# A change to a kernel

A Trainium2 kernel in raw Bass. Each change is traced through the code before it is run; then its result is given, and at the end why.

## The inputs

The reference program's inputs, by name, type and shape:

~~~text
x: float32 [2, 512, 256]
ctx_1024: float32 [2, 1024, 256]
mask_1x1xSxS2_ik0: int32 [1, 1, 512, 1024]
mask_BxSxS2_bk0: bool [2, 512, 1024]
L0_xattn_Wq: float32 [256, 256]
L0_xattn_bq: float32 [256]
L0_xattn_Wk: float32 [256, 256]
L0_xattn_bk: float32 [256]
L0_xattn_Wv: float32 [256, 256]
L0_xattn_bv: float32 [256]
L0_xattn_Wo: float32 [256, 256]
L0_xattn_bo: float32 [256]
L0_ffn_w_red: float32 [256, 16]
L0_ffn_wg: float32 [8, 16]
L0_ffn_W1: float32 [8, 256, 512]
L0_ffn_b1: float32 [8, 512]
L0_ffn_W2: float32 [8, 512, 256]
L0_ffn_b2: float32 [8, 256]
L1_xattn_Wq: float32 [256, 256]
L1_xattn_Wk: float32 [256, 256]
L1_xattn_Wv: float32 [256, 256]
L1_xattn_gq: float32 [256]
L1_xattn_bq: float32 [256]
L1_xattn_gk: float32 [256]
L1_xattn_bk: float32 [256]
L1_xattn_gv: float32 [256]
L1_xattn_bv: float32 [256]
L1_ffn_sg: float32 [704, 256]
L1_ffn_su: float32 [704, 256]
L1_ffn_sd: float32 [256, 704]
L1_ffn_rg: float32 [7, 704, 256]
L1_ffn_ru: float32 [7, 704, 256]
L1_ffn_rd: float32 [7, 256, 704]
L1_ffn_wr: float32 [7, 256]
L1_ffn_rb: float32 [7]
~~~

## The kernel

This version passes the check below. Parts that the changes do not touch are left out, as marked.

~~~python
from contextlib import ExitStack
import concourse.bass as bass
from concourse import mybir
F32 = mybir.dt.float32
BF16 = mybir.dt.bfloat16
I32 = mybir.dt.int32
U32 = mybir.dt.uint32
U8 = mybir.dt.uint8
ALU = mybir.AluOpType
ACT = mybir.ActivationFunctionType
AX = mybir.AxisListType.X
D = 256
H = 16
HD = 16
NB = 2
S = 512
SK = 1024
FK = 256
NT = NB * S // 128
VW = HD + 1
VT = H * VW + 16
E0, F0 = 8, 512
E1, F1 = 7, 704
# ... lines 24 to 30 left out
SLOT = 2 * 2 * F1 + NJ1 * D
# ... lines 32 to 35 left out
MAGIC = float(0x5F3759DF)
CONSTS = 14
class Steps:
    def __init__(self, sem, n=0):
        self.sem, self.n = sem, n
    def up(self):
        self.n += 1
        return self.sem, 1
    def now(self):
        return self.sem, self.n
def build(nc, A, out):
# ... lines 47 to 49 left out
    def sem(name):
        if name not in made:
            made[name] = ctx.enter_context(nc.semaphore(name))
        return made[name]
    def sb(name, shape, dt):
        return ctx.enter_context(nc.sbuf_tensor(name, shape, dt))
    X = sb("X", [128, NT, D], F32)
    XT = sb("XT", [128, 2, NT * 128], F32)
# ... lines 58 to 62 left out
    BC = sb("BC", [128, 2, D], F32)
# ... lines 64 to 66 left out
    VR = sb("VR", [128, 8 * VT], F32)
    VV = VR[:, :].rearrange("p (t v) -> p t v", v=VT)
# ... lines 69 to 77 left out
    W = sb("W", [128, 8 * SLOT], F32)
    a0 = 4 * SLOT
    QT = W[:, a0:a0 + 4096].rearrange("p (g n) -> p g n", g=NG)
    KT = W[:, a0 + 4096:a0 + 6144].rearrange("p (g n) -> p g n", g=NG)
    PX = [PR[:, :].rearrange("p (i n) -> p i n", i=8), W[:, a0 + 6144:a0 + 10240].rearrange("p (i n) -> p i n", i=8)]
    NM = W[:, a0 + 10240:a0 + 11264].rearrange("p (i q n) -> p i q n", i=2, q=4)
    RB = [W[:, o:o + 2048].rearrange("p (t c) -> p t c", c=32 * H) for o in (a0 + 7168, a0 + 14336)]
    RW = W[:, a0 + 16384:a0 + 17408].rearrange("p (t c) -> p t c", c=D)
    WH = W[:, 7168:9216].rearrange("p (i k n) -> p i k n", i=2, k=2)
    NV = W[:, a0 + 11264:a0 + 12288].rearrange("p (t c) -> p t c", c=D)
    mval0 = W[:, a0 + 11264:a0 + 11520]
    OB = W[:, a0 + 12288:a0 + 14336].rearrange("p (i q c) -> p i q c", i=2, c=D)
    OS = W[:, a0 + 16384:a0 + 17408].rearrange("p (i n) -> p i n", i=2)
    KTg = W[:, a0:a0 + 2048].rearrange("p (k n) -> p k n", k=2)
    QTg = W[:, a0 + 2048:a0 + 3072].rearrange("p (k n) -> p k n", k=2)
# ... lines 93 to 95 left out
    NRg = W[:, a0 + 7168:a0 + 8192].rearrange("p (t c) -> p t c", c=D)
    MIg = W[:, a0 + 8192:a0 + 9216].bitcast(I32)
    MUg = W[:, a0 + 8192:a0 + 8448].bitcast(U8)
    m0i = W[:, 0:4096].bitcast(I32).rearrange("p (q n) -> p q n", q=4)
# ... lines 100 to 106 stand in the diff
        mt.append(W[:, o + 512:o + 768])
    bsf = W[0:8, a0 + 14336:a0 + 15104]
    bsp = W[0:8, a0 + 15104:a0 + 16256].bitcast(BF16).rearrange("p (s n) -> p s n", s=3)
    Y2 = XT[:, :, :].rearrange("p k n -> p (k n)").rearrange("p (t c) -> p t c", c=D)
    ident = sb("ident", [128, 128], F32)
# ... lines 112 to 118 left out
    MV = sb("MV", [128, 16, 2], F32)
    ST = sb("ST", [128, 16, 6], F32)
    NW = sb("NW", [128, 5, 16], F32)
# ... lines 122 to 144 left out
    tei = sb("tei", [128, TILES1 + 1], I32)
    posf = sb("posf", [128, 2, NT], F32)
# ... lines 147 to 159 stand in the diff
    ys = nc.dram_tensor("scratch_y", [TILES1 * 128, D], F32).ap()
    x_v = A["x"].rearrange("(t p) c -> p t c", p=128)
# ... lines 162 to 170 left out
    LAYER0 = {"rows_dve": 4, "rows_act": 4, "rowsT_0": 2, "rowsT_1": 2, "rows_turned": 4, "logits_ps": 1, "logits": 1, "lg": 1,
# ... lines 172 to 178 stand in the diff
    STATS = {"x0_0": 1, "x0_1": 2, "rows0_0": 3, "rows0_1": 4, "keys1": 5, "vals1": 6, "x1_0": 7, "x1_1": 8, "q1_0": 9, "q1_1": 10,
             "rows1_0": 11, "rows1_1": 12}
    def at(l, name, n):
        return sem(name), l * LAYER0[name] + n
    def turn4(bank, rows, k):
        for t in range(4):
            m = pe.transpose(PS[:, bank, t * 128:(t + 1) * 128], rows[t][:, k * 128:(k + 1) * 128], ident[:, :])
        return m
# ... lines 187 to 199 left out
    def heads(rows):
        return rows.rearrange("p (h v) -> p h v", v=32)[:, :, 0:HD]
    def by_head(row):
        return row.rearrange("p (h d) -> p h d", d=HD)
    def half(bank, j):
        return PS[:, bank, (j % 2) * 256:(j % 2 + 1) * 256]
    def projected(bank, j, wi, src, c):
        for k in range(2):
            m = pe.matmul(half(bank, j), src[:, k, c:c + 128], WP[:, wi, k, :], start=(k == 0), stop=(k == 1))
        return m
    own = Steps(sem("dve_own"))
# ... lines 211 to 227 stand in the diff
            if come[i]:
                dve.wait_ge(*come[i])
            dve.bn_stats(ST[:, c0 + i, :], srcs[i]).then_inc(*v.up())
        dve.wait_ge(*v.now())
# ... lines 232 to 239 stand in the diff
        return act.activation(dst, src, ACT.Identity, bias=NW[:, 4, i:i + 1], scale=NW[:, 2, i:i + 1])
# ... lines 241 to 244 left out
    def load_rows(l):
        for i, n in enumerate(["bv", "bo"] if l == 0 else ["gv", "bv"]):
            sp.dma_start(BC[:, i, :], row_bc(A[f"L{l}_xattn_{n}"])).then_inc(sem("bc"), 16)
# ... lines 248 to 250 left out
                     A["L0_ffn_W1"][e].rearrange("(k p) n -> p k n", p=128)).then_inc(sem(f"w_{e}"), 16)
# ... lines 252 to 256 left out
        up = W[:, o:o + 4 * F1].rearrange("p (k w n) -> p k w n", k=2, w=2)
# ... lines 258 to 296 left out
        dve.scalar_tensor_tensor(kt, val, cols[:, 10, 0:1], kt, ALU.mult, ALU.add).then_inc(sem("masked"), 1)
# ... lines 298 to 312 left out
    def pool_start():
# ... lines 314 to 327 left out
        for dst, pattern, by in ((iota_e, [[1, 8]], 0), (iota_j, [[128, 8]], 0), (iota_t, [[1, TILES1]], 0), (rowe, [[0, 1]], 1)):
# ... lines 329 to 335 stand in the diff
            pool.tensor_tensor(bsf, bsf, bsp[:, s, :], ALU.subtract).then_inc(sem("bias_parts"), 1)
# ... lines 337 to 341 left out
        pool.dma_start(BS[:, :], bd.rearrange("s e n -> (s e) n")).then_inc(sem("bs"), 16)
# ... lines 343 to 352 stand in the diff
        act.wait_ge(sem("stats"), STATS["x0_0"])
        for i in (2, 3):
            normal_act(i, XN[:, i, :], X[:, i, :]).then_inc(sem("xn_act"), 1)
# ... lines 356 to 359 left out
        act.activation(XT[:, 0, 0:512], PS[:, 6, :], ACT.Copy).then_inc(sem("xt_0"), 1)
        for g in range(2, 4):
            keys_out(0, g, g)
        act.wait_ge(sem("stats"), STATS["x0_1"])
        for i in (6, 7):
            normal_act(i, XN[:, i, :], X[:, i, :]).then_inc(sem("xn_act"), 1)
# ... lines 366 to 380 left out
    def queries_out(l, b, g, bank):
        act.wait_ge(*at(l, "q_ps", 4 * b + g + 1))
        act.activation(QT[:, g, 512 * b:512 * b + 512], PS[:, bank, :], ACT.Identity, bias=cb[:, (0, 3)[l], g:g + 1],
                       scale=cols[:, 0, g:g + 1] if l == 0 else cb[:, 2, g:g + 1]).then_inc(sem("qt"), 1)
    def pe_start():
# ... lines 386 to 397 left out
        def queries(b, g):
# ... lines 399 to 404 left out
            projected_heads(bank, 1, g, XT[:, :, 512 * b:512 * b + 512]).then_inc(sem("q_ps"), 1)
# ... lines 406 to 409 left out
        keys(3)
# ... lines 411 to 416 stand in the diff
            if j % 2:
# ... lines 418 to 422 left out
        pe.wait_ge(*at(0, "qt", 4))
# ... lines 424 to 431 stand in the diff
        dve.tensor_tensor(cb[:, 0, :], cols[:, 4, :], cols[:, 0, :], ALU.mult).then_inc(*v.up())
# ... lines 433 to 438 left out
        dve.wait_ge(*v.now())
        dve.tensor_tensor(cb[:, 1, :], cb[:, 1, :], cols[:, 3, :], ALU.add).then_inc(sem("col_bias"), 1)
        settle(v, dve.memset(VR[:, 0:4 * VT], 1.0))
        for b in range(NB):
            tiles = range(4 * b, 4 * b + 4)
            statistics(v, [X[:, t, :] for t in tiles], [(sem(f"x{b}"), 16)] * 4, 4 * b).then_inc(sem("stats"), 1)
            dve.wait_ge(sem("stats"), STATS[f"x0_{b}"])
            for i in (4 * b, 4 * b + 1):
# ... lines 447 to 453 stand in the diff
                              half(4 + j // 2, j).rearrange("p (h d) -> p h d", d=HD),
                              BC[:, 0, :].rearrange("p (h d) -> p h d", d=HD), ALU.add).then_inc(sem("vals"), 1)
        dve.wait_ge(*at(0, "turned", 4))
        dve.tensor_copy(XT[:, 1, 512:1024], PS[:, 7, :]).then_inc(sem("xt_1"), 1)
# ... lines 458 to 460 left out
        for _ in range(2):
            settle(v, dve.tensor_scalar(junk[0:24, :], rowe[:, :], 8.0, -8.0, ALU.is_ge, ALU.mult))
            settle(v, dve.tensor_tensor(rowe[:, :], rowe[:, :], junk[0:24, :], ALU.add))
        dve.tensor_reduce(hm[:, :], ident[:, :].rearrange("p (h d) -> p h d", d=HD), AX, ALU.add).then_inc(*v.up())
        key_counts_dve(v, 0, 0, 4)
        dve.tensor_scalar(mval0, mc[0][:, 0, :], 0.0, -1.0e30, ALU.is_equal, ALU.mult).then_inc(*v.up())
# ... lines 467 to 487 stand in the diff
            b, g, u = s // 4, s % 4, 8 * s + i
            j, r = i % 4, 32 * (i % 4)
# ... lines 490 to 495 stand in the diff
                c = 512 * b + 128 * (2 * (i // 4) + q)
                m = pe.matmul(PS[:, u % 3, q * FK:(q + 1) * FK], QT[r:r + 32, g, c:c + 128],
                              KT[r:r + 32, g, b * FK:(b + 1) * FK], start=True, stop=True)
            m.then_inc(sem("m_full"), 1)
        def turn_max(s):
            nonlocal uses7
# ... lines 502 to 507 stand in the diff
            uses7 += 1
        def weights(s, i):
            b, g, u = s // 4, s % 4, 8 * s + i
            kb, r = i // 4, 32 * (i % 4)
            if i == 0:
                pe.wait_ge(*at(l, "free7", uses7))
            if u >= 3:
                pe.wait_ge(*at(l, "e_free", u - 2))
            pe.matmul(PS[:, 3 + u % 3, :], KT[r:r + 32, g, b * FK + kb * 128:b * FK + (kb + 1) * 128],
                      QT[r:r + 32, g, 512 * b:512 * (b + 1)], start=True, stop=True).then_inc(sem("e_full"), 1)
        def outputs(s):
            nonlocal uses6
            b, g = s // 4, s % 4
            if uses6:
                pe.wait_ge(*at(l, "free6", uses6))
            pe.wait_ge(*at(l, "e_free", 8 * s + 8))
            for kb in range(2):
                for j in range(4):
                    h = 4 * g + j
                    m = pe.matmul(PS[32 * j:32 * j + 32, 6, :], VV[:, 2 * b + kb, h * VW:h * VW + 32], PX[s % 2][:, 4 * kb + j, :],
                                  start=(kb == 0), stop=(kb == 1), skip_group_check=True)
            m.then_inc(sem("full6"), 1)
            uses6 += 1
            assert uses6 == out_use(l, s)
        def turn_out(s):
            nonlocal uses7
            pe.wait_ge(*at(l, "free6", uses6))
            pe.wait_ge(*at(l, "free7", uses7))
            for q in range(4):
                m = pe.transpose(PS[:, 7, q * 128:(q + 1) * 128], OS[:, s % 2, q * 128:(q + 1) * 128], ident[:, :])
            m.then_inc(sem("full7"), 1)
# ... lines 539 to 567 stand in the diff
            pe.wait_ge(*at(1, "qt", 4))
# ... lines 569 to 571 left out
        for s in range(8):
            more = s < 7
            if more:
# ... lines 575 to 598 stand in the diff
                scores(s + 1, 6)
# ... lines 600 to 620 stand in the diff
        front_turn(l, 1)
        front_logits(l, 1)
    def dve_attend(l, v):
        uses7 = 0
        def top(s, i):
            u = 8 * s + i
            dve.wait_ge(*at(l, "m_full", u + 1))
            q, c = 2 * (i // 4), 32 * (i % 4) + ROW_MAX
            dve.tensor_reduce(NM[:, s % 2, q:q + 2, c], PS[:, u % 3, :].rearrange("p (q n) -> p q n", q=2), AX, ALU.max
                              ).then_inc(sem("m_free"), 1)
        def add_max(s):
# ... lines 632 to 634 left out
            qt = QT[:, s % 4, 512 * (s // 4):512 * (s // 4) + 512]
            dve.tensor_tensor(qt, qt, PS[:, 7, :], ALU.add).then_inc(sem("free7"), 1)
        def divide(s):
            nonlocal uses7
            b, g = s // 4, s % 4
            uses7 += 1
            dve.wait_ge(*at(l, "full7", uses7))
            o = PS[:, 7, :].rearrange("p (q j v) -> p q j v", q=4, v=32)
            settle(v, dve.reciprocal(rlf[:, :, :], o[:, :, :, HD]))
# ... lines 644 to 650 stand in the diff
        def close_turn(b):
            nonlocal uses7
            uses7 += 1
# ... lines 654 to 708 stand in the diff
        else:
            close(1)
        front_rows(l, v, 1)
        front_take(l, 1)
    def act_attend(l):
        def weights(s, i):
            u = 8 * s + i
            act.wait_ge(*at(l, "e_full", u + 1))
            if s >= 2 and i == 0:
                act.wait_ge(*at(l, "full6", out_use(l, s - 2)))
# ... lines 719 to 767 stand in the diff
            pe.wait_ge(*at(1, "xn_act", 2 * b + 2))
            for k in range(2):
                if b:
                    pe.wait_ge(*at(1, f"xt_{k}", 1))
                turn4(6 + k, [XN[:, 4 * b + j, :] for j in range(4)], k).then_inc(sem("turned"), 1)
# ... lines 773 to 784 left out
        pe.wait_ge(sem("q1_rows"), 4)
# ... lines 786 to 792 left out
            statistics(v, [X[:, t, :] for t in tiles], [None] * 4, 4 * b).then_inc(sem("stats"), 1)
            dve.wait_ge(sem("stats"), STATS[f"x1_{b}"])
            for i in (4 * b, 4 * b + 1):
                normal_dve(i, XN[:, i, :], X[:, i, :]).then_inc(sem("xn_dve"), 1)
# ... lines 797 to 810 left out
                   ).then_inc(sem("stats"), 1)
        dve.wait_ge(sem("stats"), STATS["q1_0"])
        for j in range(2):
            normal_dve(8 + j, heads(RB[0][:, j, :]), by_head(half(4, j))).then_inc(sem("q1_rows"), 1)
        dve.wait_ge(*at(1, "turned", 4))
        dve.tensor_copy(XT[:, 1, 512:1024], PS[:, 7, :]).then_inc(sem("xt_1"), 1)
    def act_queries1():
        def x_rows(b):
            act.wait_ge(sem("stats"), STATS[f"x1_{b}"])
            for i in (4 * b + 2, 4 * b + 3):
                normal_act(i, XN[:, i, :], X[:, i, :]).then_inc(sem("xn_act"), 1)
        x_rows(0)
        act.wait_ge(*at(1, "turned", 1))
        act.activation(XT[:, 0, 0:512], PS[:, 6, :], ACT.Copy).then_inc(sem("xt_0"), 1)
        x_rows(1)
        act.wait_ge(sem("stats"), STATS["q1_0"])
        for j in range(2, 4):
            normal_act(8 + j, heads(RB[0][:, j, :]), by_head(half(5, j))).then_inc(sem("q1_rows"), 1)
        act.wait_ge(*at(1, "turned", 3))
        act.activation(XT[:, 0, 512:1024], PS[:, 6, :], ACT.Copy).then_inc(sem("xt_0"), 1)
        for i in range(2):
            act.wait_ge(sem("q1_ps"), 3 + i)
            act.activation(RW[:, 2 * i:2 * i + 2, :], PS[:, 2 + i, :].rearrange("p (t c) -> p t c", c=D), ACT.Copy
# ... lines 834 to 851 stand in the diff
    def pe_general(l):
        asked, answered = sem(f"g{l}_asked"), sem(f"g{l}_answered")
        turns = 0
        def turn():
            nonlocal turns
            if turns:
                pe.wait_ge(answered, turns)
            turns += 1
        def outputs(h):
            for kb in range(8):
                m = pe.matmul(PS[:, 4, h * VW:(h + 1) * VW], PTg[:, kb * 128:(kb + 1) * 128], VV[:, kb, h * VW:(h + 1) * VW],
                              start=(kb == 0), stop=(kb == 7))
            return m
# ... lines 865 to 868 left out
        for b in range(NB):
# ... lines 870 to 891 left out
            for qb in range(4):
# ... lines 893 to 908 left out
                if l == 0:
                    c0 = (4 * b + qb) * 128
# ... lines 911 to 917 left out
    def dve_general(l, v):
        asked, answered = sem(f"g{l}_asked"), sem(f"g{l}_answered")
# ... lines 920 to 926 left out
        def normal_rows(gamma):
            statistics(v, [half(2 + j // 2, j) for j in range(4)], [None] * 4).then_inc(*v.up())
            dve.wait_ge(*v.now())
# ... lines 930 to 933 left out
            return m
# ... lines 935 to 941 stand in the diff
            dve.wait_ge(sem("vv1"), 4)
        dve.wait_ge(*at(l, "bc", 32))
# ... lines 944 to 947 left out
        bc = [BC[:, i, :].rearrange("p (h d) -> p h d", d=HD) for i in range(2)]
        for b in range(NB):
# ... lines 950 to 990 left out
            for qb in range(4):
# ... lines 992 to 1013 left out
                if l == 1:
                    dve.tensor_tensor(x, x, ob, ALU.add).then_inc(*v.up())
                    masked_keys(0).then_inc(answered, 1)
                    continue
                masked_keys(0).then_inc(answered, 1)
                turn()
# ... lines 1020 to 1027 stand in the diff
            dve.wait_ge(sem("stats"), STATS["q1_1"])
        if l == 0:
            for i, name in enumerate(LAYER0_FAST):
                dve.memset(ST[:, i, 0:1], 0.0).then_inc(sem(name), LAYER0_FAST[name])
                dve.wait_ge(sem(name), LAYER0_FAST[name])
        dve.wait_ge(*v.now())
# ... lines 1034 to 1041 left out
    def sp_general(l):
# ... lines 1043 to 1049 left out
        for b in range(NB):
# ... lines 1051 to 1054 left out
            for qb in range(4):
# ... lines 1056 to 1058 left out
                else:
                    sp.dma_start(MUg, A["mask1"][b, qb * 128:(qb + 1) * 128, :]).then_inc(sem(f"g{l}_mask"), 16)
# ... lines 1061 to 1065 left out
    def front_turn(l, b):
        pe.wait_ge(*at(l, "rows_dve", 2 * b + 2))
        pe.wait_ge(*at(l, "rows_act", 2 * b + 2))
# ... lines 1069 to 1093 stand in the diff
        tiles = range(4 * b, 4 * b + 4)
        statistics(v, [X[:, t, :] for t in tiles], [None] * 4, 4 * b).then_inc(sem("stats"), 1)
        dve.wait_ge(sem("stats"), STATS[f"rows{l}_{b}"])
        for i in (4 * b, 4 * b + 1):
# ... lines 1098 to 1109 stand in the diff
        if l == 0:
            dve.tensor_copy(lg, ps).then_inc(sem("logits"), 1)
        else:
# ... lines 1113 to 1118 stand in the diff
        for i in (4 * b + 2, 4 * b + 3):
# ... lines 1120 to 1126 stand in the diff
        def pe_any():
            pe_general(l)
# ... lines 1129 to 1131 left out
        def dve_any():
            v = Steps(sem(f"dve_a{l}"))
            dve_general(l, v)
            for b in range(NB):
                dve.wait_ge(*v.now())
                front_rows(l, v, b)
                front_take(l, b)
        def act_any():
            act_general(l)
# ... lines 1141 to 1150 stand in the diff
        r2 = R2[:, :, 0:n]
        settle(v, dve.tensor_tensor(r2, P, bb(top, n), ALU.not_equal))
        settle(v, dve.scalar_tensor_tensor(r2, r2, 100.0, iota_e[:, 0:n].unsqueeze(1).to_broadcast([128, NT, n]), ALU.mult, ALU.add))
# ... lines 1154 to 1174 left out
    def routes(v, l, n, choices, oh_all, counts):
# ... lines 1176 to 1207 left out
        total, way, more = ends[:, n - 1:n], ne[:, 1, 0:1], ne[:, 1, 1:2]
# ... lines 1209 to 1231 left out
    def act_ffn0():
# ... lines 1233 to 1235 left out
        act.activation(mu1, m1i, ACT.Copy).then_inc(sem("mu"), 1)
        act.wait_ge(sem("pads"), 1)
        act.wait_ge(sem("stats"), STATS["keys1"])
        for j in range(2, 4):
            normal_act(j, heads(RB[0][:, j, :]), by_head(half(3, j))).then_inc(sem("nk_rows"), 1)
        act.wait_ge(sem("stats"), STATS["vals1"])
        for j in range(2, 4):
            normal_act(4 + j, NV[:, j, :], half(5, j)).then_inc(sem("nv_rows"), 1)
    def pool_ffn0():
# ... lines 1245 to 1250 stand in the diff
        pe.wait_ge(sem("wp_0"), 16)
        for j in range(4):
            m = projected(2 + j // 2, j, 0, CTf, KCOLS[j])
# ... lines 1254 to 1263 left out
        for _ in softmax_rows(v, 0, E0):
            pass
        for _ in first_max(v, R1[:, :, 0:E0], E0, oh, gw[:, 0, :], rs[:, 4, :]):
            pass
        for _ in routes(v, 0, E0, [oh], oh, COUNTS0):
# ... lines 1269 to 1273 left out
                   ).then_inc(sem("stats"), 1)
        dve.wait_ge(sem("pads"), 1)
        dve.wait_ge(sem("stats"), STATS["keys1"])
# ... lines 1277 to 1279 left out
                   ).then_inc(sem("stats"), 1)
        dve.wait_ge(sem("stats"), STATS["vals1"])
        for j in range(2):
            normal_dve(4 + j, NV[:, j, :], half(4, j)).then_inc(sem("nv_rows"), 1)
# ... lines 1284 to 1296 left out
            def up(i):
                bk = i % 2
                pe.wait_ge(sem("xs_ready"), i + 1)
                if i < E0:
                    pe.wait_ge(*at(0, f"w_{i}", 32))
                if i > 1:
                    pe.wait_ge(sem("gelu"), i - 1)
                pe.matmul(PS[:, bk, :], OHE[0:24, i, :], BS[:, 0:F0], start=True, stop=False)
                for k in range(2):
                    m = pe.matmul(PS[:, bk, :], XS[:, i % 2, k, :], W[:, bass.ds(hold[i] * EXP0 + k * F0, F0)],
                                  start=False, stop=(k == 1))
                m.then_inc(sem("up"), 1)
# ... lines 1309 to 1327 left out
                        pe.wait_ge(sem("nv_rows"), 4)
# ... lines 1329 to 1341 left out
            pe.wait_ge(sem("bs"), 16)
# ... lines 1343 to 1357 left out
                act.wait_ge(sem("up"), i + 1)
# ... lines 1359 to 1376 left out
                    dve.wait_ge(sem("up"), i - 1)
# ... lines 1378 to 1550 left out
        for _ in steps:
# ... lines 1552 to 1713 left out
def laid_out(i, np):
# ... lines 1715 to 1721 left out
    for n in ("Wq", "Wk", "Wv", "Wo"):
        a[f"L0_xattn_{n}T"] = c(i[f"L0_xattn_{n}"].T)
    for n in ("Wq", "Wk"):
# ... lines 1725 to 1735 stand in the diff
        a[n + "T"] = c(i["L1_ffn_" + n].transpose(0, 2, 1))
# ... lines 1737 to 1750 left out
~~~

## The check

Each version is built for the chip and then run in the instruction-level simulator with its race detector on. The run must end, and the outputs must be finite and agree with the reference within bounds. A version can fail by a data race, a semaphore race, a deadlock, NaN or inf, wrong values, a read of memory that it has not written, or a refusal by the build. The simulator fills memory that was never written with NaN and refuses most reads of bytes that still belong to an earlier tile.

## Change 1, to the kernel above

~~~diff
--- before.py
+++ after.py
@@ -100,7 +100,6 @@
     mu0 = W[:, 4096:6144].bitcast(BF16).rearrange("p (q n) -> p q n", q=4)
     mu1 = W[:, a0:a0 + 4096].bitcast(BF16).rearrange("p (q n) -> p q n", q=8)
     m1i = W[:, a0 + 14336:a0 + 16384].bitcast(U8).rearrange("p (q n) -> p q n", q=8)
-    xrT = W[0:16, a0 + 11264:a0 + 12288]
     mc, mt = [], []
     for o in (6144, a0 + 6144):
         mc.append(W[:, o:o + 512].rearrange("p (q n) -> p q n", q=2))
@@ -147,13 +146,14 @@
     posi = sb("posi", [128, 2, NT], I32)
     gw = sb("gw", [128, 2, NT], F32)
     rs = sb("rs", [128, 6, NT], F32)
-    wred = sb("wred", [128, 2, 16], F32)
+    wrT = sb("wrT", [16, D], F32)
+    ones16 = sb("ones16", [16, 128], F32)
+    WGC = sb("WGC", [128, 2, 8], F32)
     wr = sb("wr", [128, 2, E1], F32)
     rbb = sb("rbb", [128, E1], F32)
-    wg = sb("wg", [8, 16], F32)
-    wgs = sb("wgs", [8, 8], F32)
-    wgn = sb("wgn", [8, 16], F32)
     wgT = sb("wgT", [16, 8], F32)
+    wgq = sb("wgq", [16, 8], F32)
+    wgs = sb("wgs", [128, 3, 8], F32)
     PS = ctx.enter_context(nc.psum_tensor("PS", [128, 8, 512], F32))
     bd = nc.dram_tensor("scratch_bias", [3, 8, 768], BF16).ap()
     xs = nc.dram_tensor("scratch_x", [TILES1 * 128, D], F32).ap()
@@ -172,7 +172,7 @@
               "ex": 1, "onehot": 1, "ranks": 1, "counts": 1, "pos": 1, "tiles": 1, "scattered": 16 * NT, "flag": 1, "count": 1,
               "counted": 1, "bc": 32, "wp_1": 16, "wp_3": 16, "xt_0": 2, "xt_1": 2, "turned": 4,
               "xn_dve": 4, "xn_act": 4, "m": 16, "mu": 1, "kt": 4, "qt": 8, "q_ps": 8, "k_ps": 4}
-    LAYER0_FAST = {"masked": 4, "m_full": 64, "m_free": 64, "e_full": 64, "e_free": 64, "full6": 12, "free6": 12, "full7": 20, "free7": 20}
+    LAYER0_FAST = {"masked": 4, "m_full": 64, "m_free": 64, "e_full": 64, "e_free": 64, "full6": 10, "free6": 10, "full7": 18, "free7": 18}
     LAYER0.update(LAYER0_FAST)
     LAYER0.update({f"w_{e}": 32 for e in range(8)})
     LAYER0.update({f"got_{t}": 16 for t in range(NT)})
@@ -211,17 +211,17 @@
     def settle(v, ins):
         ins.then_inc(*v.up())
         dve.wait_ge(*v.now())
-    def inverse_root(v, c0, n):
+    def inverse_root_steps(v, c0, n):
         var = MV[:, c0:c0 + n, 1]
         a, b, y, t = (NW[:, i, c0:c0 + n] for i in range(4))
         dve.tensor_scalar(a, var, EPS, -0.5, ALU.add, ALU.mult).then_inc(*v.up())
         settle(v, dve.tensor_scalar(b, var, EPS, None, ALU.add))
         settle(v, dve.tensor_scalar(y.bitcast(I32), b.bitcast(I32), -0.5, MAGIC, ALU.mult, ALU.add))
         for _ in range(3):
+            yield
             settle(v, dve.tensor_tensor(t, y, y, ALU.mult))
             settle(v, dve.tensor_tensor(t, t, a, ALU.mult))
             settle(v, dve.scalar_tensor_tensor(y, t, 1.5, y, ALU.add, ALU.mult))
-        return y
     def statistics(v, srcs, come, c0=0):
         n = len(srcs)
         for i in range(n):
@@ -232,8 +232,9 @@
         for i in range(n):
             dve.bn_aggr(MV[:, c0 + i, :], ST[:, c0 + i, :]).then_inc(*v.up())
         dve.wait_ge(*v.now())
-        y = inverse_root(v, c0, n)
-        return dve.scalar_tensor_tensor(NW[:, 4, c0:c0 + n], MV[:, c0:c0 + n, 0], -1.0, y, ALU.mult, ALU.mult)
+        for _ in inverse_root_steps(v, c0, n):
+            pass
+        return dve.scalar_tensor_tensor(NW[:, 4, c0:c0 + n], MV[:, c0:c0 + n, 0], -1.0, NW[:, 2, c0:c0 + n], ALU.mult, ALU.mult)
     def normal_dve(i, dst, src):
         return dve.tensor_scalar(dst, src, MV[:, i, 0:1], NW[:, 2, i:i + 1], ALU.subtract, ALU.mult)
     def normal_act(i, dst, src):
@@ -329,7 +330,7 @@
             pool.iota(dst[:, :], pattern=pattern, base=0, channel_multiplier=by,
                       allow_small_or_imprecise_dtypes=True).then_inc(c, 1)
         pool.memset(NM[:, :, :, :], 0.0).then_inc(c, 1)
-        pool.wait_ge(sem("small"), 48)
+        pool.wait_ge(sem("small"), 32)
         pool.tensor_copy(bsp[:, 0, :], bsf).then_inc(sem("bias_parts"), 1)
         for s in range(2):
             pool.wait_ge(sem("bias_parts"), 2 * s + 1)
@@ -343,10 +344,10 @@
     def act_start():
         act.dma_start(cols[:, :, :], A["cols"]).then_inc(sem("col"), 16)
         load_keys0()
-        act.dma_start(wg[:, :], A["L0_ffn_wg"]).then_inc(sem("small"), 16)
+        act.dma_start(wgT[:, :], A["L0_ffn_wgT"]).then_inc(sem("small2"), 16)
         act.dma_start(bsf[:, 0:F0], A["L0_ffn_b1"]).then_inc(sem("small"), 16)
         act.dma_start(bsf[:, F0:F0 + D], A["L0_ffn_b2"]).then_inc(sem("small"), 16)
-        act.dma_start(wred[:, :, :], A["L0_ffn_w_red"].rearrange("(k p) g -> p k g", p=128)).then_inc(sem("small2"), 16)
+        act.dma_start(wrT[:, :], A["L0_ffn_w_redT"]).then_inc(sem("small2"), 16)
         act.dma_start(wr[:, :, :], A["L1_ffn_wrT"].rearrange("(k p) g -> p k g", p=128),
                       allow_slow_non_contiguous=True).then_inc(sem("small2"), 16)
         act.dma_start(rbb[:, :], row_bc(A["L1_ffn_rb"])).then_inc(sem("small2"), 16)
@@ -411,6 +412,11 @@
         pe.wait_ge(sem("wh1"), 16)
         for g in range(NG):
             queries(0, g)
+        pe.wait_ge(sem("wg_sq"), 1)
+        pe.wait_ge(*at(0, "qt", 3))
+        for k in range(2):
+            pe.matmul(PS[:, 2, k * 8:(k + 1) * 8], wrT[:, k * 128:(k + 1) * 128], wgT[:, :], start=True, stop=True)
+        pe.matmul(PS[:, 2, 16:24], ones16[:, :], wgq[:, :], start=True, stop=True).then_inc(sem("wg_ps"), 1)
         pe.wait_ge(*at(0, "wp_1", 16))
         for j in range(4):
             m = projected(4 + j // 2, j, 1, CTf, KCOLS[j])
@@ -424,8 +430,6 @@
         pe.wait_ge(*at(0, "counted", 1))
         for g in range(NG):
             queries(1, g)
-        pe.wait_ge(sem("wg_dve"), 1)
-        pe.transpose(PS[0:16, 7, 0:8], wgn[:, :], ident[0:8, 0:8]).then_inc(sem("wgT_turned"), 1)
     def dve_start():
         v = own
         dve.wait_ge(sem("col"), 16)
@@ -447,7 +451,26 @@
                 normal_dve(i, XN[:, i, :], X[:, i, :]).then_inc(sem("xn_dve"), 1)
         dve.wait_ge(*at(0, "turned", 2))
         dve.tensor_copy(XT[:, 1, 0:512], PS[:, 7, :]).then_inc(sem("xt_1"), 1)
+        dve.memset(ones16[:, :], 1.0).then_inc(*v.up())
+        dve.wait_ge(*v.now())
+        dve.wait_ge(sem("small2"), 64)
+        dve.tensor_tensor(wgq[:, :], wgT[:, :], wgT[:, :], ALU.mult).then_inc(sem("wg_sq"), 1)
         dve.wait_ge(*at(0, "bc", 32))
+        dve.wait_ge(*at(0, "xn_act", 4))
+        dve.wait_ge(*at(0, "xn_dve", 4))
+        dve.tensor_tensor(X[:, :, :], X[:, :, :], BC[:, 1, :].unsqueeze(1).to_broadcast([128, NT, D]), ALU.add
+                          ).then_inc(sem("x_bo"), 1)
+        dve.wait_ge(sem("wg_ps"), 1)
+        y, t, a = (wgs[:, i, :] for i in range(3))
+        settle(v, dve.tensor_scalar(a, PS[:, 2, 16:24], 1e-8, None, ALU.max))
+        settle(v, dve.tensor_scalar(y.bitcast(I32), a.bitcast(I32), -0.5, MAGIC, ALU.mult, ALU.add))
+        for _ in range(4):
+            settle(v, dve.tensor_tensor(t, y, y, ALU.mult))
+            settle(v, dve.tensor_tensor(t, t, a, ALU.mult))
+            settle(v, dve.tensor_scalar(t, t, -0.5, 1.5, ALU.mult, ALU.add))
+            settle(v, dve.tensor_tensor(y, y, t, ALU.mult))
+        dve.tensor_tensor(WGC[:, :, :], PS[:, 2, 0:16].rearrange("p (k e) -> p k e", k=2),
+                          y.unsqueeze(1).to_broadcast([128, 2, 8]), ALU.mult).then_inc(sem("wgc"), 1)
         for j in range(4):
             dve.wait_ge(sem("vals_ps"), j // 2 + 1)
             dve.tensor_tensor(VV[:, j, 0:H * VW].rearrange("p (h v) -> p h v", v=VW)[:, :, 0:HD],
@@ -467,21 +490,8 @@
         flag_dve(v, 0, 1)
         dve.wait_ge(*at(0, "kt", 4))
         mask_keys(0, 0)
-        dve.wait_ge(sem("small"), 48)
-        settle(v, dve.tensor_tensor(wgn[:, :], wg[:, :], wg[:, :], ALU.mult))
-        settle(v, dve.tensor_reduce(wgs[:, 0:1], wgn[:, :], AX, ALU.add))
-        settle(v, dve.tensor_scalar(wgs[:, 1:2], wgs[:, 0:1], 1e-8, None, ALU.max))
-        settle(v, dve.tensor_scalar(wgs[:, 2:3].bitcast(I32), wgs[:, 1:2].bitcast(I32), -0.5, MAGIC, ALU.mult, ALU.add))
-        for _ in range(4):
-            settle(v, dve.tensor_tensor(wgs[:, 3:4], wgs[:, 2:3], wgs[:, 2:3], ALU.mult))
-            settle(v, dve.tensor_tensor(wgs[:, 3:4], wgs[:, 3:4], wgs[:, 1:2], ALU.mult))
-            settle(v, dve.tensor_scalar(wgs[:, 3:4], wgs[:, 3:4], -0.5, 1.5, ALU.mult, ALU.add))
-            settle(v, dve.tensor_tensor(wgs[:, 2:3], wgs[:, 2:3], wgs[:, 3:4], ALU.mult))
-        dve.tensor_scalar(wgn[:, :], wg[:, :], wgs[:, 2:3], None, ALU.mult).then_inc(sem("wg_dve"), 1)
-        dve.wait_ge(sem("wgT_turned"), 1)
-        dve.tensor_copy(wgT[:, :], PS[0:16, 7, 0:8]).then_inc(sem("wg_dve"), 1)
     def out_use(l, s):
-        return s + 1 + (2 if l == 0 and s >= 5 else 0)
+        return s + 1 + (1 if l == 0 and s >= 5 else 0)
     def pe_attend(l):
         uses6 = uses7 = 0
         def scores(s, i):
@@ -490,6 +500,8 @@
             if i == 0:
                 if l == 0:
                     pe.wait_ge(*at(0, "masked", min(s, 3) + 1))
+                elif s > 3:
+                    pe.wait_ge(*at(1, "qt", 4 + s - 3))
             if u >= 3:
                 pe.wait_ge(*at(l, "m_free", u - 2))
             for q in range(2):
@@ -502,6 +514,8 @@
             pe.wait_ge(*at(l, "m_free", 8 * s + 8))
             if uses7:
                 pe.wait_ge(*at(l, "free7", uses7))
+            if l == 1 and 2 < s < 7:
+                pe.wait_ge(*at(1, "qt", 4 + s - 2))
             for q in range(4):
                 m = pe.transpose(PS[:, 7, q * 128:(q + 1) * 128], NM[:, s % 2, q, :], ident[:, :])
             m.then_inc(sem("full7"), 1)
@@ -539,29 +553,29 @@
             uses7 += 1
         def close_turn(b):
             nonlocal uses6, uses7
-            if b == 0:
-                pe.wait_ge(*at(0, "wp_3", 16))
             pe.wait_ge(*at(l, "free7", uses7))
             pe.wait_ge(*at(l, "free6", uses6))
             for k in range(2):
                 turn4(6 + k, [OB[:, b, j, :] for j in range(4)], k).then_inc(sem(("full6", "full7")[k]), 1)
             uses6, uses7 = uses6 + 1, uses7 + 1
         def close_project(b):
-            nonlocal uses6, uses7
+            pe.wait_ge(*at(0, "wp_3", 16))
             pe.wait_ge(*at(l, "free6", uses6))
             pe.wait_ge(*at(l, "free7", uses7))
+            pe.wait_ge(*at(l, "m_free", 64))
+            if b:
+                pe.wait_ge(*at(l, "e_free", 64))
             for j in range(4):
-                m = projected(6 + j // 2, j, 3, XT, b * 512 + 128 * j)
+                m = projected(4 * b + j // 2, j, 3, XT, b * 512 + 128 * j)
                 if j % 2:
-                    m.then_inc(sem(("full6", "full7")[j // 2]), 1)
-            uses6, uses7 = uses6 + 1, uses7 + 1
+                    m.then_inc(sem("closed"), 1)
         def late_queries(g):
             nonlocal uses7
             pe.wait_ge(sem("q1_rows"), 8)
             pe.wait_ge(*at(l, "free7", uses7))
             turned_heads(7, RB[1], g).then_inc(sem("q_ps"), 1)
-            pe.wait_ge(*at(1, "qt", 4 + g + 1))
         if l == 0:
+            pe.wait_ge(sem("wgc"), 1)
             pe.wait_ge(*at(0, "qt", 8))
         else:
             pe.wait_ge(*at(1, "masked", 4))
@@ -575,24 +589,16 @@
                 scores(s + 1, 0)
                 scores(s + 1, 1)
             turn_max(s)
-            if l == 0 and s == 6:
+            if l == 0 and s == 7:
                 close_project(0)
-            if more:
-                scores(s + 1, 2)
-            weights(s, 0)
-            if more:
-                scores(s + 1, 3)
-            weights(s, 1)
             if s == 1 and l == 1:
                 pe.wait_ge(sem("vv1"), 4)
             if s:
                 outputs(s - 1)
-            if more:
-                scores(s + 1, 4)
-            weights(s, 2)
-            if more:
-                scores(s + 1, 5)
-            weights(s, 3)
+            for i in range(4):
+                if more:
+                    scores(s + 1, 2 + i)
+                weights(s, i)
             if s:
                 turn_out(s - 1)
             if more:
@@ -600,21 +606,17 @@
             weights(s, 4)
             if more:
                 scores(s + 1, 7)
-            for i in range(5, 8):
-                weights(s, i)
-            if s in (1, 2) and l == 1:
-                late_queries(2 * s - 2)
-                late_queries(2 * s - 1)
+            weights(s, 5)
+            if l == 1 and 1 < s < 6:
+                late_queries(s - 2)
+            weights(s, 6)
+            weights(s, 7)
             if s == 5 and l == 0:
                 close_turn(0)
-        pe.wait_ge(*at(l, "free6", uses6))
-        pe.wait_ge(*at(l, "free7", uses7))
+        outputs(7)
         front_turn(l, 0)
-        pe.wait_ge(*at(l, "rowsT_0", 1))
-        outputs(7)
+        turn_out(7)
         front_logits(l, 0)
-        pe.wait_ge(*at(l, "rowsT_1", 1))
-        turn_out(7)
         if l == 0:
             close_turn(1)
             close_project(1)
@@ -644,7 +646,6 @@
             dst = OB[:, b, :, 64 * g:64 * (g + 1)].rearrange("p q (j d) -> p q j d", d=HD)
             dve.tensor_tensor(dst, o[:, :, :, 0:HD], bb(rlf[:, :, :], HD), ALU.mult).then_inc(sem("free7"), 1)
         def close(b):
-            nonlocal uses7
             x = X[:, 4 * b:4 * b + 4, :]
             dve.wait_ge(*at(l, "free7", uses7))
             settle(v, dve.tensor_tensor(x, x, OB[:, b, :, :], ALU.add))
@@ -654,55 +655,63 @@
             dve.wait_ge(*at(l, "full7", uses7))
             dve.tensor_copy(XT[:, 1, b * 512:(b + 1) * 512], PS[:, 7, :]).then_inc(sem("free7"), 1)
         def close_project(b):
-            nonlocal uses7
-            uses7 += 1
             dve.wait_ge(sem("x_bo"), 1)
-            use6 = (7, 12)[b]
             for j in range(2):
-                dve.wait_ge(*at(l, ("full6", "full7")[j], (use6, uses7)[j]))
+                dve.wait_ge(sem("closed"), 2 * b + j + 1)
                 xj = X[:, 4 * b + 2 * j:4 * b + 2 * j + 2, :]
-                dve.tensor_tensor(xj, xj, PS[:, 6 + j, :].rearrange("p (t c) -> p t c", c=D), ALU.add
-                                  ).then_inc(sem(("free6", "free7")[j]), 1)
-            dve.wait_ge(*at(l, "free6", use6))
-            dve.wait_ge(*at(l, "free7", uses7))
+                dve.tensor_tensor(xj, xj, PS[:, 4 * b + j, :].rearrange("p (t c) -> p t c", c=D), ALU.add).then_inc(*v.up())
+            dve.wait_ge(*v.now())
         def late_queries():
+            c0 = 12
             dve.wait_ge(sem("q1_raw"), 2)
-            dve.wait_ge(sem("pads"), 2)
-            statistics(v, [RW[:, j, :] for j in range(4)], [None] * 4, 12).then_inc(sem("stats"), 1)
+            for i in range(4):
+                dve.bn_stats(ST[:, c0 + i, :], RW[:, i, :]).then_inc(*v.up())
+                yield
+            dve.wait_ge(*v.now())
+            for i in range(4):
+                dve.bn_aggr(MV[:, c0 + i, :], ST[:, c0 + i, :]).then_inc(*v.up())
+            yield
+            dve.wait_ge(*v.now())
+            for _ in inverse_root_steps(v, c0, 4):
+                yield
+            dve.scalar_tensor_tensor(NW[:, 4, c0:c0 + 4], MV[:, c0:c0 + 4, 0], -1.0, NW[:, 2, c0:c0 + 4], ALU.mult, ALU.mult
+                                     ).then_inc(sem("stats"), 1)
             dve.wait_ge(sem("stats"), STATS["q1_1"])
-            for j in range(2):
-                normal_dve(12 + j, heads(RB[1][:, j, :]), by_head(RW[:, j, :])).then_inc(sem("q1_rows"), 1)
         for i in range(8):
             top(0, i)
             if l == 0 and i < 3:
                 mask_keys(0, 1 + i)
+        late = late_queries() if l == 1 else iter(())
         for s in range(8):
             more = s < 7
             if more:
                 top(s + 1, 0)
                 top(s + 1, 1)
             add_max(s)
-            if l == 0 and s == 6:
+            if l == 0 and s == 7:
                 close_project(0)
             if more:
                 for i in range(2, 6):
                     top(s + 1, i)
+                    if s < 2:
+                        next(late, None)
             if s:
                 divide(s - 1)
             if more:
                 top(s + 1, 6)
+                next(late, None)
                 top(s + 1, 7)
-            if s == 0 and l == 1:
-                late_queries()
-            if s == 5:
-                if l == 0:
-                    close_turn(0)
-                else:
-                    close(0)
-            if s == 6:
+            if s == 1:
+                for _ in late:
+                    pass
+            if s == 5 and l == 0:
+                close_turn(0)
+            if s == 5 and l == 1:
+                close(0)
+            if s == 7:
                 front_rows(l, v, 0)
+        divide(7)
         front_take(l, 0)
-        divide(7)
         if l == 0:
             close_turn(1)
             close_project(1)
@@ -719,49 +728,35 @@
             act.activation(PX[s % 2][:, i, :], PS[:, 3 + u % 3, :], ACT.Exp).then_inc(sem("e_free"), 1)
         def take_out(s):
             act.wait_ge(*at(l, "full6", out_use(l, s)))
-            if s == 0 and l == 1:
-                act.wait_ge(sem("q1_rows"), 8)
             act.activation(OS[:, s % 2, :], PS[:, 6, :], ACT.Copy).then_inc(sem("free6"), 1)
         def close_turn(b):
-            act.wait_ge(*at(l, "full6", (6, 11)[b]))
+            act.wait_ge(*at(l, "full6", (6, 10)[b]))
             act.activation(XT[:, 0, b * 512:(b + 1) * 512], PS[:, 6, :], ACT.Copy).then_inc(sem("free6"), 1)
-        def late_queries():
+        def late_rows(j):
             act.wait_ge(sem("stats"), STATS["q1_1"])
-            for j in range(2, 4):
-                normal_act(12 + j, heads(RB[1][:, j, :]), by_head(RW[:, j, :])).then_inc(sem("q1_rows"), 1)
+            act.wait_ge(sem("pads"), 2)
+            normal_act(12 + j, heads(RB[1][:, j, :]), by_head(RW[:, j, :])).then_inc(sem("q1_rows"), 1)
         for s in range(8):
-            weights(s, 0)
-            weights(s, 1)
             if s:
                 take_out(s - 1)
-            for i in range(2, 8):
+            for i in range(8):
                 weights(s, i)
-            if s == 0 and l == 1:
-                late_queries()
-            if s in (1, 2) and l == 1:
-                queries_out(1, 1, 2 * s - 2, 7)
-                queries_out(1, 1, 2 * s - 1, 7)
+                if l == 1 and s == 2 and i < 4:
+                    late_rows(i)
+            if l == 1 and 1 < s < 6:
+                queries_out(1, 1, s - 2, 7)
             if s == 5 and l == 0:
                 close_turn(0)
+        take_out(7)
         front_scale(l, 0)
         front_copy(l, 0)
-        take_out(7)
         if l == 0:
-            act.wait_ge(sem("reduced"), 1)
-            act.activation(xrT[:, 0:512], PS[0:16, 0, :], ACT.Copy).then_inc(sem("reduced_out"), 1)
             close_turn(1)
         front_scale(l, 1)
         front_copy(l, 1)
     def sp_attend(l):
         for i in range(3):
             prefetch(l, i)
-    def pool_attend(l):
-        if l == 0:
-            pool.wait_ge(*at(0, "xn_dve", 4))
-            pool.wait_ge(*at(0, "xn_act", 4))
-            pool.wait_ge(*at(0, "bc", 32))
-            pool.tensor_tensor(X[:, :, :], X[:, :, :], BC[:, 1, :].unsqueeze(1).to_broadcast([128, NT, D]), ALU.add
-                               ).then_inc(sem("x_bo"), 1)
     def pe_queries1():
         def turn_x(b):
             pe.wait_ge(*at(1, "xn_dve", 2 * b + 2))
@@ -834,18 +829,14 @@
                            ).then_inc(sem("q1_raw"), 1)
         for g in range(NG):
             queries_out(1, 0, g, (0, 1, 6, 7)[g])
+        act.wait_ge(sem("vv1_pads"), 1)
+        act.wait_ge(sem("vals_pool"), 8)
+        for j in range(4):
+            act.activation(VV[:, j, 0:H * VW].rearrange("p (h v) -> p h v", v=VW)[:, :, 0:HD], by_head(NV[:, j, :]), ACT.Copy
+                           ).then_inc(sem("vv1"), 1)
     def pool_queries1():
-        settled = sem("vals_pool")
         pool.memset(RB[1], 0.0).then_inc(sem("pads"), 1)
-        pool.memset(VR[:, 0:4 * VT], 1.0).then_inc(settled, 1)
-        pool.wait_ge(*at(1, "bc", 32))
-        pool.wait_ge(sem("nv_rows"), 4)
-        for j in range(4):
-            pool.tensor_tensor(NV[:, j, :], NV[:, j, :], BC[:, 0, :], ALU.mult).then_inc(settled, 1)
-            pool.wait_ge(settled, j + 2)
-            pool.tensor_tensor(VV[:, j, 0:H * VW].rearrange("p (h v) -> p h v", v=VW)[:, :, 0:HD],
-                               NV[:, j, :].rearrange("p (h d) -> p h d", d=HD),
-                               BC[:, 1, :].rearrange("p (h d) -> p h d", d=HD), ALU.add).then_inc(sem("vv1"), 1)
+        pool.memset(VR[:, 0:4 * VT], 1.0).then_inc(sem("vv1_pads"), 1)
     def general_turns(l):
         block = 2 * H + 1 + (2 if l == 0 else 0)
         return 8 + 4 * block, [8 + qb * block for qb in range(4)]
@@ -935,7 +926,7 @@
         if l == 0:
             dve.wait_ge(sem("bd"), 16)
             dve.wait_ge(*at(0, "qt", 8))
-            dve.wait_ge(sem("wg_dve"), 2)
+            dve.wait_ge(sem("x_bo"), 1)
         else:
             dve.wait_ge(*at(1, "qt", 4))
             dve.wait_ge(sem("q1_raw"), 2)
@@ -1020,8 +1011,7 @@
                 c0 = (4 * b + qb) * 128
                 dve.tensor_copy(XT[:, :, c0:c0 + 128], PS[:, 7, 0:256].rearrange("p (k n) -> p k n", k=2)).then_inc(answered, 1)
                 turn()
-                settle(v, dve.tensor_tensor(x, x, PS[:, 7, 256:512], ALU.add))
-                dve.tensor_tensor(x, x, BC[:, 1, :], ALU.add).then_inc(answered, 1)
+                dve.tensor_tensor(x, x, PS[:, 7, 256:512], ALU.add).then_inc(answered, 1)
         dve.wait_ge(answered, turns)
         if l == 1:
             dve.memset(ST[:, 15, 0:1], 0.0).then_inc(sem("stats"), 1)
@@ -1069,25 +1059,18 @@
         for k in range(2):
             if b:
                 pe.wait_ge(*at(l, f"rowsT_{k}", 1))
-            turn4(6 + k, [OB[:, b, j, :] for j in range(4)], k).then_inc(sem("rows_turned"), 1)
+            turn4(k, [OB[:, b, j, :] for j in range(4)], k).then_inc(sem("rows_turned"), 1)
     def front_logits(l, b):
         for k in range(2):
             pe.wait_ge(*at(l, f"rowsT_{k}", b + 1))
-        pe.wait_ge(sem("small2"), 48)
+        pe.wait_ge(sem("small2"), 64)
         if l == 0:
+            pe.wait_ge(sem("wgc"), 1)
+        n, w = ((E0, WGC), (E1, wr))[l]
+        for t in range(4 * b, 4 * b + 4):
             for k in range(2):
-                m = pe.matmul(PS[0:16, b, :], wred[:, k, :], XT[:, k, b * 512:(b + 1) * 512], start=(k == 0), stop=(k == 1))
-            m.then_inc(sem("reduced"), 1)
-            if b:
-                pe.wait_ge(sem("reduced_out"), 2)
-                pe.wait_ge(sem("wg_dve"), 2)
-                for t in range(NT):
-                    m = pe.matmul(PS[:, 2, t * 8:(t + 1) * 8], xrT[:, t * 128:(t + 1) * 128], wgT[:, :], start=True, stop=True)
-        else:
-            for t in range(4 * b, 4 * b + 4):
-                for k in range(2):
-                    m = pe.matmul(PS[:, 2, t * 8:t * 8 + E1], XT[:, k, t * 128:(t + 1) * 128], wr[:, k, :],
-                                  start=(k == 0), stop=(k == 1))
+                m = pe.matmul(PS[:, 2, t * 8:t * 8 + n], XT[:, k, t * 128:(t + 1) * 128], w[:, k, :],
+                              start=(k == 0), stop=(k == 1))
         if b:
             m.then_inc(sem("logits_ps"), 1)
     def front_rows(l, v, b):
@@ -1098,12 +1081,9 @@
             normal_dve(i, OB[:, i // 4, i % 4, :], X[:, i, :]).then_inc(sem("rows_dve"), 1)
     def front_take(l, b):
         dve.wait_ge(*at(l, "rows_turned", 2 * b + 2))
-        dve.tensor_copy(XT[:, 1, b * 512:(b + 1) * 512], PS[:, 7, :]).then_inc(sem("rowsT_1"), 1)
+        dve.tensor_copy(XT[:, 1, b * 512:(b + 1) * 512], PS[:, 1, :]).then_inc(sem("rowsT_1"), 1)
         if b == 0:
             return
-        if l == 0:
-            dve.wait_ge(sem("reduced"), 2)
-            dve.tensor_copy(xrT[:, 512:1024], PS[0:16, 1, :]).then_inc(sem("reduced_out"), 1)
         n = (E0, E1)[l]
         ps, lg = PS[:, 2, 0:64].rearrange("p (t e) -> p t e", e=8)[:, :, 0:n], LG[:, :, 0:n]
         dve.wait_ge(*at(l, "logits_ps", 1))
@@ -1113,6 +1093,7 @@
             dve.tensor_tensor(lg, ps, rbb[:, :].unsqueeze(1).to_broadcast([128, NT, E1]), ALU.add).then_inc(sem("logits"), 1)
         dve.wait_ge(*at(l, "logits", 1))
         dve.wait_ge(*at(l, "rows_act", 4))
+        dve.wait_ge(sem("bs"), 16)
         dve.memset(junk[:, :], 0.0).then_inc(sem("join"), 1)
     def front_scale(l, b):
         act.wait_ge(sem("stats"), STATS[f"rows{l}_{b}"])
@@ -1120,7 +1101,7 @@
             normal_act(i, OB[:, i // 4, i % 4, :], X[:, i, :]).then_inc(sem("rows_act"), 1)
     def front_copy(l, b):
         act.wait_ge(*at(l, "rows_turned", 2 * b + 1))
-        act.activation(XT[:, 0, b * 512:(b + 1) * 512], PS[:, 6, :], ACT.Copy).then_inc(sem("rowsT_0"), 1)
+        act.activation(XT[:, 0, b * 512:(b + 1) * 512], PS[:, 0, :], ACT.Copy).then_inc(sem("rowsT_0"), 1)
     def attention(l):
         def dve_fast():
             dve_attend(l, Steps(sem(f"dve_a{l}")))
@@ -1141,10 +1122,7 @@
             for b in range(NB):
                 front_scale(l, b)
                 front_copy(l, b)
-                if l == 0 and b == 0:
-                    act.wait_ge(sem("reduced"), 1)
-                    act.activation(xrT[:, 0:512], PS[0:16, 0, :], ACT.Copy).then_inc(sem("reduced_out"), 1)
-        return {1: (lambda: pe_attend(l), dve_fast, lambda: act_attend(l), lambda: pool_attend(l), lambda: sp_attend(l)),
+        return {1: (lambda: pe_attend(l), dve_fast, lambda: act_attend(l), lambda: None, lambda: sp_attend(l)),
                 0: (pe_any, dve_any, act_any, lambda: None, lambda: sp_general(l))}
     def first_max(v, P, n, oh, top, idx):
         settle(v, dve.tensor_reduce(top, P, AX, ALU.max))
@@ -1245,6 +1223,13 @@
         pool.wait_ge(sem("join"), 1)
         pool.memset(RB[0], 0.0).then_inc(sem("pads"), 1)
         scatter(0, 1)
+        pool.wait_ge(*at(1, "bc", 32))
+        pool.wait_ge(sem("nv_rows"), 4)
+        for i, op in enumerate((ALU.mult, ALU.add)):
+            for j in range(4):
+                if i:
+                    pool.wait_ge(sem("vals_pool"), j + 1)
+                pool.tensor_tensor(NV[:, j, :], NV[:, j, :], BC[:, i, :], op).then_inc(sem("vals_pool"), 1)
     def pe_ffn0():
         pe.wait_ge(sem("join"), 1)
         routes_pe(0, E0)
@@ -1725,11 +1710,12 @@
         w = np.zeros((D, H, 32), np.float32)
         w[:, :, 0:HD] = i[f"L0_xattn_{n}"].T.reshape(D, H, HD)
         a[f"L0_xattn_{n}H"] = w.reshape(D, 32 * H)
-    for n in ("L0_xattn_bq", "L0_xattn_bk", "L0_xattn_bv", "L0_xattn_bo", "L0_ffn_w_red", "L0_ffn_wg", "L0_ffn_W1",
+    for n in ("L0_xattn_bq", "L0_xattn_bk", "L0_xattn_bv", "L0_xattn_bo", "L0_ffn_W1",
               "L0_ffn_b1", "L0_ffn_W2", "L0_ffn_b2", "L1_xattn_Wq", "L1_xattn_Wk", "L1_xattn_Wv", "L1_xattn_gq",
               "L1_xattn_bq", "L1_xattn_gk", "L1_xattn_bk", "L1_xattn_gv", "L1_xattn_bv", "L1_ffn_rb"):
         a[n] = c(i[n])
-    a["L1_ffn_wrT"] = c(i["L1_ffn_wr"].T)
+    for n in ("L1_ffn_wr", "L0_ffn_w_red", "L0_ffn_wg"):
+        a[n + "T"] = c(i[n].T)
     for n in ("sg", "su", "sd"):
         a[n + "T"] = c(i["L1_ffn_" + n].T)
     for n in ("rg", "ru", "rd"):
~~~

### Trace

1. Hunks in order.
- `xrT` is dropped. `wrT`, `ones16`, `WGC`, `wgq` and a [128,3,8] `wgs` replace `wred`, `wg` and `wgn`.
- `LAYER0_FAST` totals become full6/free6 10 and full7/free7 18.
- `inverse_root` becomes a generator, and `statistics` drains it.
- `small` goes to 32 and `small2` to 64.
- The gate product moves into PE start (bank 2) and DVE start. The `x_bo` add moves from Pool to DVE.
- `out_use` gets +1. New `qt` waits enter `scores` and `turn_max`.
- `close_project` uses banks 0/1 and 4/5 with `closed`. The PE loop and late queries are reordered.
- DVE late statistics are interleaved. ACT `take_out` moves ahead of the weights, and `late_rows` runs at s == 2.
- Values of layer 1 are scaled by Pool in `pool_ffn0` and copied by ACT.
- `front_*` use banks 0/1 and one logits matmul. Host layout changes to match.

2. Is each gate operand written first, and with the right shape? `small2` gets wgT, wrT, wr and rbb, 4 × 16 = 64, and DVE waits for 64 before squaring. `ones16` is settled before `wg_sq`. The matmuls are [16,128] by [16,8] giving [128,8] at columns 0:8 and 8:16, and ones by squares at 16:24. Each has start and stop both true, so clearing the bank's written bits harms no open sum. DVE reads one PSUM tensor per instruction. `small` has two DMAs left, 32. PE waits `wgc` before the attention scores enter bank 2. The banks of `queries(1, g)` are in left-out lines, though PE passes `counted` first. Nothing printed fails.

3. Can the start now deadlock? DVE waits `xn_act` 4 after both b trips of its statistics, so ACT can reach tiles 6 and 7. It then waits `wg_ps`, for which PE needs `wg_sq` (already issued by DVE) and qt 3 (from ACT). No printed line closes a cycle.

4. Counts. Layer 0 full6 is 8 outputs + 2 turns = 10. For s = 4 `out_use` is 5, close_turn(0) is 6, s = 5 gives 7, s = 7 gives 9 and close_turn(1) gives 10, matching `(6, 10)[b]`. full7 is 8 + 8 + 2 = 18. All agree.

5. Banks 0/1 at the end. `close_project(0)` waits m_free 64, and DVE takes the result on `closed` 1 and 2. `front_turn` waits `rows_dve` 2, which follows those reads. Banks 4/5 wait e_free 64 for b = 1. At the tail, PE runs outputs(7), front_turn(0), turn_out(7), while DVE runs front_rows(0), divide(7), front_take(0), which is acyclic.

6. Late queries, layer 1, bank 7. At s = 2 PE has made 3 maxima turns and 2 output turns, so `late_queries(0)` waits free7 5, which divide(1) supplies. ACT's `queries_out` gives qt 5. `turn_max(3)` waits 4 + 3 - 2 = 5 and `scores(4, 0)` waits 4 + 4 - 3 = 5. The last is g = 3 at s = 5: qt 8 is waited for by `turn_max(6)` and `scores(7, 0)`. That protocol holds.

7. What do the late rows read, and is it still there? `late_rows(j)` reads `RW[:, j, :]`. The printed views are `RW = W[:, a0 + 16384:a0 + 17408]` as four rows of 256 and `OS = W[:, a0 + 16384:a0 + 17408]` as two halves of 512. They are the same bytes: OS half 0 is RW rows 0 and 1, and half 1 is rows 2 and 3. No hunk moves either. The removed lines were `if s == 0 and l == 1:` / `act.wait_ge(sem("q1_rows"), 8)`, the guard that all eight rows had been made before OS was filled.

8. ACT, layer 1, by trips.
- s = 0: `weights(0, 0..7)` only.
- s = 1: `take_out(0)` writes OS[:, 0, :], destroying RW rows 0 and 1, then weights.
- s = 2: `take_out(1)` writes OS[:, 1, :], destroying rows 2 and 3. Then weights(2,0), late_rows(0), weights(2,1), late_rows(1), weights(2,2), late_rows(2), weights(2,3), late_rows(3).

So every late row normalises attention output with the statistics of the raw queries. RB[1], the queries of batch 1, holds wrong numbers. Could DVE's statistics be hit too? Its four `bn_stats` run in trip 0 beside top(1, 2..5), and PE issues outputs(0) after turn_max(1), which waits m_free 16, so those reads are earlier. Only the normalisation sees overwritten bytes.

9. Is the new read ordered after the new write? The language often requires waits for dependences on one engine too, since pipelines are deep. The Trainium skill's VectorE page (DVE Perf Modes) measured the same kind of stale read for a ScalarE accumulator output used by the next operation, so queue order alone is no data order.

For rows 0 and 1: `take_out(0)` raises free6, PE's `turn_out(0)` waits for it before weights(1,4), and ACT waits later e_full values, so the write is complete and ordered.

For row 2: `take_out(1)` raises free6 2. PE first waits for that in `turn_out(1)`, which stands after all four trips of `for i in range(4)`, thus after weights(2,3). ACT reaches `late_rows(2)` having waited e_full 19, from u = 18. That matmul waited e_free 16, the exp weights(1,7), which was issued before `take_out(1)`. The intervening scores wait m_free from tops, and DVE's `divide(0)` and earlier work need only the first output. `stats` and `pads` come from DVE and Pool without free6 2. No chain orders the write of OS[:, 1, 0:256] before the read of RW[:, 2, :].

10. Row 3 for comparison: u = 19 waits e_free 17, the exp weights(2,0), issued after `take_out(1)`. Completion in order on ACT would cover it; row 2 lacks even that.

11. Remaining places. Pool's `vals_pool` mult counts 1..4, the adds wait j + 1, and ACT waits 8 and `vv1_pads` before copying into VV; PE waits vv1 4. DVE's general path waits `x_bo` and drops its own BC add, so bo enters once. The logits matmul uses XT with WGC [128,2,8], equal to w_red times the normalised gate. These close on printed lines.

12. Weighing. The removed guard lets OS overwrite RW before the late rows are made. The values of batch 1 in layer 1 would be wrong on every schedule, visible at the final comparison. Earlier, inside the run, the detector meets an ACT write of OS[:, 1, :] and an ACT read of RW[:, 2, :] that no semaphore orders. A data race is forecast first, with wrong values as the alternative if the detector accepts queue order on one engine.

Verdict before the run: it fails with a data race (chance of passing: 4 in 100).

### Result

The version failed with a data race.

~~~text
RaceCondition: Single-core race (core 0)
READ(W) without proper synchronization with prior op WRITE(W) which is Activation instruction #175, but this READ is only synchronized with Activation instructions through #174.
Prior Instruction I-16187 : ACT Activation wait:S[full6]>=12 out=[dt.float32@W_set+34304:[[34816, 128], [1, 512]]] in=[dt.float32@PS_set+3072:[[4096, 128], [1, 512]], 0, 1, 0] func=ActivationFunctionType.Copy  update:S[free6]++1
Current Instruction I-16203 : ACT Activation wait:S[pads]>=2 out=[dt.float32@W_set+32768:[[34816, 128], [32, 16], [1, 16]]] in=[dt.float32@W_set+34304:[[34816, 128], [1, 256]], dt.float32@NW_set+78:[[80, 128], [1, 1]], dt.float32@NW_set+46:[[80, 128], [1, 1]], 0] func=ActivationFunctionType.Identity  update:S[q1_rows]++1
~~~

## Trying a fix

Steps 7 to 9 found it: `take_out(1)` fills W_set+34304 (`OS` half 1, #175) and `late_rows(2)` reads it as `RW` row 2, ordered only through #174. A wait alone would keep lost rows; `OS` needs other bytes, and `NV`'s are spent by then.

~~~diff
--- before.py
+++ after.py
@@ -88,5 +88,5 @@
     mval0 = W[:, a0 + 11264:a0 + 11520]
     OB = W[:, a0 + 12288:a0 + 14336].rearrange("p (i q c) -> p i q c", i=2, c=D)
-    OS = W[:, a0 + 16384:a0 + 17408].rearrange("p (i n) -> p i n", i=2)
+    OS = W[:, a0 + 11264:a0 + 12288].rearrange("p (i n) -> p i n", i=2)
     KTg = W[:, a0:a0 + 2048].rearrange("p (k n) -> p k n", k=2)
     QTg = W[:, a0 + 2048:a0 + 3072].rearrange("p (k n) -> p k n", k=2)
~~~

`RW` then survives until all four late rows are made. In layer 1 `outputs(0)` waits `vv1` 4, so `NV` has been read before `take_out(0)` writes there. In layer 0 `outputs(0)` follows m_free 16, behind every `mask_keys` that likely reads `mval0`; `xrT` is gone. No count changes. The remaining risk is a left-out user of those bytes, or a later fault that this race hid. Chance of passing: 86 in 100.

The patched version passed the check.

The pass confirms that the moved view keeps `RW` intact and that no left-out line clashed with the new bytes on the path run, which the try had only guessed for `mval0`. The general path was not shown to run, and the patched version was not run on a chip. The patch cures the fault: it adds no wait and gives up no part of the change.

## Why change 1 failed

Two views over the same bytes cannot both hold live data: the last read through one has to come before the write through the other that takes the bytes over. The rule follows from the printed definitions of `OS` and `RW`. Before the change, `act.wait_ge(sem("q1_rows"), 8)` before the first `take_out` protected the shared bytes.

A chip would compute wrong results too (inferred from the code, not run), since even strictly ordered execution normalises attention output instead of queries.

The trace in hindsight. The forecast was right, with the right cause. Step 7 decided it by finding the shared bytes and the removed wait, and step 9 named the exact pair.

Recounted, these hold: full6 10, full7 18, free7 5 at the first late query, and qt 5 to 8. The result confirms that the checker does not take ACT queue order as data order. It does not show the wrong values of steps 8 and 12; those follow from the code, not run. Step 2 left the banks of `queries(1, g)` to left-out lines, and step 3 found no cycle only in printed lines; the patched version's pass bears both out.

To carry over. When a change delays the last read of a buffer and drops a wait, list every view over the same bytes. Check that each write through another view that takes the bytes over is issued, and ordered by a wait or an explicit drain, after that read, even when both run on one engine.
